# A change to a kernel

A Trainium2 kernel in raw Bass. Each change is traced through the code before it is run; then its result is given, and at the end why.

## The inputs

From the reference program:

~~~python
kernel_name = 'mk_xattn_ffn_d1_seqx_r4_23f5b4'
~~~

The reference program's inputs, by name, type and shape:

~~~text
x: float32 [4, 512, 512]
itok_BxS_13_99985: int32 [4, 512]
ctx_2048: float32 [4, 512, 512]
L0_ffn_w_gate: float32 [2048, 512]
L0_ffn_w_up: float32 [2048, 512]
L0_ffn_w_down: float32 [512, 2048]
L0_ffn_ln_weight: float32 [2048]
~~~

## The kernel

This version passes the check below. Parts that the changes do not touch are left out, as marked.

~~~python
from contextlib import ExitStack
import concourse.bass as bass
from concourse import mybir
ALU = mybir.AluOpType
ACT = mybir.ActivationFunctionType
AXX = mybir.AxisListType.X
F32 = mybir.dt.float32
F16 = mybir.dt.float16
BF16 = mybir.dt.bfloat16
I32 = mybir.dt.int32
ABSMAX = bass.bass_isa.ReduceOp.absmax
SUM = bass.bass_isa.ReduceOp.add
P = 128
ROUNDER = 1.5 * 2.0**23
LN_EPS = 1e-5
RMS_EPS = 1e-6
QUANT_EPS = 1e-5
QMAX = 127.0
VOCAB = 25000
XN_SCALE = 2.0**10
def routed_experts_then_quantised_ffn(
    nc: bass.Bass,
# ... lines 23 to 30 left out
):
    T, D = x.shape
    E = experts.shape[0]
    F = w_gate.shape[0]
    KC = D // P
    NT = T // P
    NX = E - 1
    NS = NX + NT
    CPP = T // P
    NC = F // D
    FK = F // P
    PER_EXPERT = VOCAB // E
    CE = 2 * KC * D
    WCH = 2048
    WN = D * F // P // WCH
    assert (T, D, E, F) == (2048, 512, 4, 2048) and experts.shape[1] == D and WN == 4
    ctx = ExitStack()
    with ctx:
        def sb(name, shape, dt):
            return ctx.enter_context(nc.sbuf_tensor(name, shape, dt))
        def sem(name):
            return ctx.enter_context(nc.semaphore(name))
        X1 = sb("X1", [P, NT * D], F32)
        CT = sb("CT", [P, E * CE], F16)
        WT = sb("WT", [P, 3 * D * F // P], BF16)
        STAGE = sb("STAGE", [P, 2 * WN * WCH], F32)
        xn = sb("xn", [P, D], F32)
        xhl = [sb(f"xhl{i}", [P, 2 * D], F16) for i in range(2)]
# ... lines 59 to 63 left out
        w_tern = sb("w_tern", [P, WCH], BF16)
# ... lines 65 to 70 left out
        C_SCALE, Z_SCALE, H_SCALE, Y_SCALE, IR, IB, RR, BB = (sc[:, i:i + 1] for i in range(8))
# ... lines 72 to 79 left out
        wmean = sb("wmean", [P, 3], F32)
        wscale = sb("wscale", [P, 3], F32)
        wq127 = sb("wq127", [P, 3], F32)
        up0, down0 = F * D // P, 2 * F * D // P
# ... lines 84 to 88 left out
        def start(cols, dt=F32):
            n = cols if dt in (F32, I32) else (cols + 1) // 2
            a = Wf[:, at[0]:at[0] + n]
            at[0] += n
            assert at[0] <= up0 // 2
            return a if dt == F32 else a.bitcast(dt)
        ident = start(P)
        ltri = start(P, BF16)
        ones = start(P, BF16)
        iota_i = start(P, I32)
        iota_p = start(P)
        iota_h = iota_p[:, 0:NT]
        tpos_i = start(CPP, I32)
        tpos = start(CPP)
        row_i = start(NT, I32)
        row = start(NT)
        tile0_i = start(NT + 1, I32)
        tile0 = start(NT + 1)
        tok = start(CPP, I32)
        PAD = CPP // 2
        ge = start(NX * CPP, BF16).rearrange("p (b c) -> p b c", b=NX)
# ... lines 110 to 116 left out
        rank = start(CPP)
        rank_i = start(CPP, I32)
        hi_i = start(CPP, I32)
        lo_i = start(CPP, I32)
        lo_hot = start(CPP * P, F16).rearrange("p (c l) -> p c l", c=CPP)
        hi_f = start(CPP * NT).rearrange("p (c h) -> p c h", c=CPP)
# ... lines 123 to 131 left out
        xsum = start(NX * 2)
        S1 = STAGE[:, WN * WCH:]
        lnw = S1[:, 0:F]
        h = S1[:, F:2 * F]
        q1x = S1[:, 2 * F:2 * F + D]
        xc = S1[:, 2 * F + D:2 * F + 2 * D]
        x_rest = S1[:, 2 * F + 2 * D:].bitcast(BF16)
        qx = [x_rest[:, i * D:(i + 1) * D] for i in range(2)]
        qxT = [x_rest[:, (2 + i) * D:(3 + i) * D].rearrange("p (k t) -> p k t", k=KC) for i in range(2)]
        S0 = STAGE[:, 0:WN * WCH]
        hw = [S0[:, i * F:(i + 1) * F] for i in range(2)]
        q1h = S0[:, 2 * F:3 * F]
# ... lines 144 to 149 left out
        g_b = [g_a[:, :], h_a[:, :]]
        oidx = sb("oidx", [P, 2], I32)
        stb = sb("stb", [P, 2, 6], F32)
        mvb = sb("mvb", [P, 2, 2], F32)
        sx = sb("sx", [P, 2, 10], F32)
        sh = sb("sh", [P, 2, 13], F32)
        psum = ctx.enter_context(nc.psum_tensor("psum", [P, 8 * 512], F32))
# ... lines 157 to 162 left out
        NB = len(ct_ps)
        tok_in = sem("tok_in")
        ctx_in = [sem(f"ctx_in{e}") for e in range(E)]
        x_in = [sem(f"x_in{s}") for s in range(NS)]
        w_in = [sem(f"w_in{c}") for c in range(3 * WN)]
        lnw_in = sem("lnw_in")
        consts = sem("consts")
        consts_f = sem("consts_f")
# ... lines 171 to 180 left out
        scale_ok = sem("scale_ok")
        ct_ps_ok = sem("ct_ps_ok")
        ct_hi = sem("ct_hi")
        ct_lo = sem("ct_lo")
# ... lines 185 to 188 left out
        xn_ok = sem("xn_ok")
        xh_ok = sem("xh_ok")
        xl_ok = sem("xl_ok")
        xT_ok = [sem(f"xT_ok{i}") for i in range(2)]
        z_ok = sem("z_ok")
        g_ok = sem("g_ok")
        h_ok = sem("h_ok")
        hh_ok = sem("hh_ok")
        hl_ok = sem("hl_ok")
        hT_ok = [sem(f"hT_ok{i}") for i in range(2)]
        y_ok = sem("y_ok")
        added = sem("added")
        merged = sem("merged")
        w_abs = sem("w_abs")
        w_tot = sem("w_tot")
        w_mul = sem("w_mul")
        w_mean = sem("w_mean")
        w_r1 = sem("w_r1")
        w_r2 = sem("w_r2")
        w_q = sem("w_q")
        wT_ok = sem("wT_ok")
        b_bn = sem("b_bn")
        b_mv = sem("b_mv")
        b_ve = sem("b_ve")
        b_r = sem("b_r")
        b_neg = sem("b_neg")
        b_xc = sem("b_xc")
        b_max = sem("b_max")
        b_inv = sem("b_inv")
        b_f = sem("b_f")
        b_a = sem("b_a")
        b_gu = sem("b_gu")
        b_q1 = sem("b_q1")
        b_q = sem("b_q")
# ... lines 223 to 242 left out
        res_ok = sem("res_ok")
        oidx_ok = sem("oidx_ok")
        out_ok = [sem(f"out_ok{i}") for i in range(2)]
        stood_apart = sem("stood_apart")
        block = ctx.enter_context(nc.Block())
        def w_chunk(c):
            a = (c % (2 * WN)) * WCH
            return STAGE[:, a:a + WCH]
        def w_dram(c):
            w, j = divmod(c, WN)
            if w < 2:
                return (w_gate, w_up)[w][j * D:(j + 1) * D, :].rearrange("(c p) h -> p c h", p=P)
            return w_down[j * P:(j + 1) * P, :]
        def x_rows(s):
            return x_extra[s] if s < NX else X1[:, (s - NX) * D:(s - NX + 1) * D]
        ABS = {3 + c: c for c in range(3 * WN)}
        QUANT = {7 + c: c for c in range(3 * WN)}
        EXPERT_ORDER = [1, 2, 3, 0]
        def live(u):
            return not isinstance(u, int) or 0 <= u < NT
        def past(u, n):
            return not isinstance(u, int) or u >= n
        def col(t, c, n=1):
            return t[:, c:c + n]
        def apart(eng, u):
            if not isinstance(u, int):
                eng.sem_inc(stood_apart, 1)
        @block.sync
        def _(sp):
            sp.dma_start(tok, token_ids.rearrange("(p c) -> p c", p=P)).then_inc(tok_in, 16)
            for e in EXPERT_ORDER:
                sp.dma_start(S1[:, e * KC * D:(e + 1) * KC * D].rearrange("p (j d) -> p j d", j=KC),
                             experts[e].rearrange("(j p) d -> p j d", p=P)).then_inc(ctx_in[e], 16)
            for c in range(WN):
                sp.dma_start(w_chunk(c).rearrange("p (c h) -> p c h", c=WCH // D), w_dram(c)).then_inc(w_in[c], 16)
            def slot_xT(s):
                sp.wait_ge(xh_ok, s + 1)
                sp.wait_ge(xl_ok, s + 1)
                if s >= 2:
                    sp.wait_ge(z_ok, s - 1)
                sp.dma_start_transpose(out=xT[s % 2][:, :, :], in_=xhl[s % 2][:, :]).then_inc(xT_ok[s % 2], 16)
            def slot_hT(s):
                sp.wait_ge(hh_ok, s + 1)
                sp.wait_ge(hl_ok, s + 1)
                if s >= 2:
                    sp.wait_ge(y_ok, s - 1)
                sp.dma_start_transpose(out=hT[s % 2][:, :, :], in_=hhl[s % 2][:, :]).then_inc(hT_ok[s % 2], 16)
            def weights_T(c):
                sp.wait_ge(w_q, c + 1)
                if c == 3 * WN - 2:
                    sp.wait_ge(merged, NX)
                sp.dma_start_transpose(
                    out=WT[:, c * WCH:(c + 1) * WCH].rearrange("p (b t) -> p b t", b=WCH // P),
                    in_=w_tern[:, :]).then_inc(wT_ok, 16)
            def tile_qxT(u, par):
                sp.wait_ge(b_q, u + 1)
                apart(sp, u)
                if past(u, 2):
                    sp.wait_ge(gu_ok, NC * (u - 1))
                    apart(sp, u)
                sp.dma_start_transpose(out=qxT[par], in_=qx[par]).then_inc(b_qT[par], 16)
            def tile_qT(u, par):
                sp.wait_ge(q_ok, u + 1)
                apart(sp, u)
                if past(u, 2):
                    sp.wait_ge(d_ok, u - 1)
                    apart(sp, u)
                else:
                    sp.wait_ge(y_ok, NS)
                sp.dma_start_transpose(out=qT[par], in_=qh).then_inc(qT_ok[par], 16)
            slot_xT(0)
            slot_xT(1)
            for t in range(NS + 1):
                if t < NS:
                    slot_hT(t)
                if t + 2 < NS:
                    slot_xT(t + 2)
                if t - 1 in QUANT:
                    weights_T(QUANT[t - 1])
            tile_qxT(0, 0)
            tile_qxT(1, 1)
            def step(u, par):
                if live(u + 2):
                    tile_qxT(u + 2, par)
                if live(u - 1):
                    tile_qT(u - 1, 1 - par)
            for u in range(2):
                step(u, u % 2)
            with sp.Fori(2, NT - 3, 2) as u:
                step(u, 0)
                step(u + 1, 1)
            for u in range(NT - 2, NT + 1):
                step(u, u % 2)
            for i in range(2):
                sp.wait_ge(out_ok[i], 16 * NT // 2)
        @block.gpsimd
        def _(pool):
            nc.gpsimd.memset(half_neg[:, :], -0.5).then_inc(consts, 1)
            nc.gpsimd.iota(tpos_i, [[1, CPP]], base=0, channel_multiplier=CPP).then_inc(consts, 1)
            nc.gpsimd.iota(iota_i, [[1, P]], base=0, channel_multiplier=0).then_inc(consts, 1)
            nc.gpsimd.iota(row_i, [[P, NT]], base=0, channel_multiplier=1).then_inc(consts, 1)
            nc.gpsimd.iota(tile0_i, [[P, NT + 1]], base=0, channel_multiplier=0).then_inc(consts, 1)
            nc.gpsimd.memset(ones, 1.0).then_inc(consts, 1)
            nc.gpsimd.memset(ltri, 1.0).then_inc(consts, 1)
            nc.gpsimd.memset(ident, 0.0).then_inc(consts, 1)
            pool.wait_ge(consts, 8)
            nc.gpsimd.affine_select(out=ltri, in_=ltri, compare_op=ALU.is_gt, fill=0.0, base=0,
                                    pattern=[[1, P]], channel_multiplier=-1).then_inc(consts, 1)
            nc.gpsimd.affine_select(out=ident, in_=ident, compare_op=ALU.not_equal, fill=1.0, base=0,
                                    pattern=[[-1, P]], channel_multiplier=1).then_inc(consts, 1)
            def gather(s):
                nc.gpsimd.indirect_dma_start(x_rows(s), None, x,
                                             bass.IndirectOffsetOnAxis(ap=idx[:, s:s + 1], axis=0)
                                             ).then_inc(x_in[s], 16)
            def slot_r(s):
                pool.wait_ge(ln_ve, s + 1)
                if s >= 4:
                    pool.wait_ge(xn_ok, s - 3)
                nc.gpsimd.tensor_tensor(col(rx, s % 4), col(ve, s % 4), half_neg[:, :], ALU.pow).then_inc(ln_r, 1)
            pool.wait_ge(idx_ok, 1)
            gather(0)
            gather(1)
            gather(2)
            pool.wait_ge(nsq_ok, E)
            nc.gpsimd.partition_all_reduce(nsq[:, 4:8], nsq[:, 0:4], P, ABSMAX).then_inc(nmax_ok, 1)
            gather(3)
            slot_r(0)
            gather(4)
            slot_r(1)
            gather(5)
            slot_r(2)
            gathered = [6]
            for t in range(NS + 1):
                if t + 3 < NS:
                    slot_r(t + 3)
                for _ in range(2):
                    if gathered[0] < NS:
                        gather(gathered[0])
                        gathered[0] += 1
                if t - 1 in QUANT:
                    c = QUANT[t - 1]
                    pool.wait_ge(w_r2, c + 1)
                    if c:
                        pool.wait_ge(wT_ok, 16 * c)
                    nc.gpsimd.tensor_scalar(w_tern[:, :], w_chunk(c), 1.0, -ROUNDER, ALU.mult, ALU.add).then_inc(w_q, 1)
                if t in QUANT:
                    c = QUANT[t]
                    w = c // WN
                    pool.wait_ge(w_mean, w + 1)
                    nc.gpsimd.tensor_scalar(w_chunk(c), w_chunk(c), col(wscale, w), ROUNDER,
                                            ALU.mult, ALU.add).then_inc(w_r1, 1)
                if t + 1 in QUANT and QUANT[t + 1] % WN == 0:
                    c = QUANT[t + 1]
                    pool.wait_ge(w_abs, c + WN)
                    nc.gpsimd.partition_all_reduce(wtot[:, c:c + WN], wsum[:, c:c + WN], P, SUM).then_inc(w_tot, 1)
            def x_scalars(u, par):
                pool.wait_ge(b_ve, u + 1)
                nc.gpsimd.tensor_tensor(sx[:, par, 1:2], sx[:, par, 0:1], half_neg[:, :], ALU.pow).then_inc(b_r, 1)
                pool.wait_ge(b_r, 2 * u + 1)
                apart(pool, u)
                nc.gpsimd.tensor_scalar(sx[:, par, 2:3], sx[:, par, 1:2], QMAX / QUANT_EPS, 0.0,
                                        ALU.mult, ALU.add).then_inc(b_r, 1)
            def x_steps(u, par):
                pool.wait_ge(b_max, u + 1)
                if past(u, 2):
                    pool.wait_ge(hb_ok, NC * (u - 1))
                apart(pool, u)
                nc.gpsimd.tensor_scalar(sx[:, par, 3:4], sx[:, par, 4:5], sx[:, par, 1:2], QUANT_EPS,
                                        ALU.mult, ALU.max).then_inc(b_a, 1)
                pool.wait_ge(b_a, u + 1)
                apart(pool, u)
                nc.gpsimd.tensor_scalar(sx[:, par, 6:8], wq127[:, 0:2], sx[:, par, 3:4], None,
                                        ALU.mult).then_inc(b_gu, 1)
            def weigh(u, par, c):
                pool.wait_ge(hb_ok, NC * u + c + 1)
                if past(u, 2):
                    pool.wait_ge(q1_ok, u - 1)
                nc.gpsimd.tensor_tensor(hw[par][:, c * D:(c + 1) * D], h[:, c * D:(c + 1) * D],
                                        lnw[:, c * D:(c + 1) * D], ALU.mult).then_inc(hw_ok, 1)
            def h_scalars(u, par):
                s = sh[:, par, :]
                pool.wait_ge(sq_ok, 2 * (u + 1))
                apart(pool, u)
                nc.gpsimd.tensor_scalar(s[:, 2:3], s[:, 0:1], s[:, 1:2], F * RMS_EPS, ALU.add, ALU.add).then_inc(p_v, 1)
                pool.wait_ge(p_v, u + 1)
                nc.gpsimd.tensor_tensor(s[:, 3:4], s[:, 2:3], half_neg[:, :], ALU.pow).then_inc(p_r, 1)
                pool.wait_ge(p_r, u + 1)
                apart(pool, u)
                nc.gpsimd.tensor_scalar(s[:, 4:5], s[:, 3:4], float(F) ** 0.5 * QMAX / QUANT_EPS, 0.0,
                                        ALU.mult, ALU.add).then_inc(p_rk, 1)
            def h_steps(u, par):
                s = sh[:, par, :]
                pool.wait_ge(v_m, u + 1)
                apart(pool, u)
                nc.gpsimd.tensor_scalar(s[:, 9:10], s[:, 7:8], s[:, 3:4], float(F) ** 0.5, ALU.mult, ALU.mult).then_inc(p_a, 1)
                pool.wait_ge(p_a, 2 * u + 1)
                apart(pool, u)
                nc.gpsimd.tensor_scalar(s[:, 10:11], s[:, 9:10], QUANT_EPS, 0.0, ALU.max, ALU.add).then_inc(p_a, 1)
                pool.wait_ge(p_a, 2 * u + 2)
                if past(u, 2):
                    pool.wait_ge(res_ok, u - 1)
                apart(pool, u)
                nc.gpsimd.tensor_scalar(s[:, 11:12], s[:, 10:11], wq127[:, 2:3], None, ALU.mult).then_inc(p_d, 1)
            def scatter(u, par):
                if past(u, 2):
                    pool.wait_ge(out_ok[par], (u - par) * 8)
                nc.gpsimd.tensor_copy(oidx[:, par:par + 1], idx[:, bass.ds(u + NX, 1)]).then_inc(oidx_ok, 1)
                pool.wait_ge(oidx_ok, u + 1)
                pool.wait_ge(res_ok, u + 1)
                apart(pool, u)
                nc.gpsimd.indirect_dma_start(out, bass.IndirectOffsetOnAxis(ap=oidx[:, par:par + 1], axis=0),
                                             res[par], None).then_inc(out_ok[par], 16)
            for u in range(2):
                x_scalars(u, u)
                x_steps(u, u)
            pool.wait_ge(lnw_in, 16)
            pool.wait_ge(w_q, 3 * WN)
            def step(u, par):
                if live(u):
                    weigh(u, par, 0)
                if live(u - 1):
                    h_steps(u - 1, 1 - par)
                if live(u):
                    weigh(u, par, 1)
                if live(u + 2):
                    x_scalars(u + 2, par)
                if live(u):
                    weigh(u, par, 2)
                if live(u + 2):
                    x_steps(u + 2, par)
                if live(u - 3):
                    scatter(u - 3, 1 - par)
                if live(u):
                    weigh(u, par, 3)
                    h_scalars(u, par)
# ... lines 478 to 485 left out
        def _(act):
            for n, e in enumerate(EXPERT_ORDER):
                act.wait_ge(ctx_in[e], 16)
                if n:
                    act.wait_ge(nsq_ok, n)
                nc.scalar.activation(CTf[:, 0:KC * D], S1[:, e * KC * D:(e + 1) * KC * D], ACT.Square,
                                     accum_out=col(nsq, e)).then_inc(nsq_ok, 1)
            act.wait_ge(scale_ok, 1)
            act.wait_ge(nsq_ok, E)
            def slot_xh(s):
                act.wait_ge(xn_ok, s + 1)
                if s >= 2:
                    act.wait_ge(xT_ok[s % 2], 16 * (s // 2))
                nc.scalar.activation(xhl[s % 2][:, 0:D], xn[:, :], ACT.Copy).then_inc(xh_ok, 1)
            for g in range(E * KC):
                e, k = EXPERT_ORDER[g // KC], g % KC
                act.wait_ge(ct_ps_ok, g + 1)
                a = e * CE + k * D
                nc.scalar.activation(CT[:, a:a + D], ct_ps[g % NB], ACT.Copy, scale=C_SCALE).then_inc(ct_hi, 1)
                if g in (4, 5):
                    slot_xh(g - 4)
            for c in range(WN, 2 * WN):
                act.dma_start(w_chunk(c).rearrange("p (c h) -> p c h", c=WCH // D), w_dram(c)).then_inc(w_in[c], 16)
            for t in range(NS):
                act.wait_ge(z_ok, t + 1)
                if t:
                    act.wait_ge(h_ok, t)
                nc.scalar.activation(g_a[:, :], z_ps[t % 2], ACT.Silu, scale=Z_SCALE).then_inc(g_ok, 1)
                if t + 2 < NS:
                    slot_xh(t + 2)
                act.wait_ge(h_ok, t + 1)
                if t >= 2:
                    act.wait_ge(hT_ok[t % 2], 16 * (t // 2))
                nc.scalar.activation(hhl[t % 2][:, 0:D], h_a[:, :], ACT.Copy).then_inc(hh_ok, 1)
                if t in ABS:
                    c = ABS[t]
                    act.wait_ge(w_in[c], 16)
                    if c:
                        act.wait_ge(w_abs, c)
                    nc.scalar.activation(w_junk, w_chunk(c), ACT.Abs, accum_out=col(wsum, c)).then_inc(w_abs, 1)
                if t - 2 in QUANT and QUANT[t - 2] < WN:
                    c = QUANT[t - 2]
                    act.wait_ge(w_q, c + 1)
                    act.dma_start(w_chunk(c + 2 * WN), w_dram(c + 2 * WN)).then_inc(w_in[c + 2 * WN], 16)
            act.wait_ge(w_q, 2 * WN)
            act.dma_start(lnw, ln_weight.partition_broadcast(P)).then_inc(lnw_in, 16)
            def tile_xc(u, par):
                act.wait_ge(b_neg, u + 1)
                if past(u, 1):
                    act.wait_ge(b_q1, u)
                nc.scalar.activation(xc, X1[:, bass.ds(u * D, D)], ACT.Identity, bias=sx[:, par, 5:6]).then_inc(b_xc, 1)
            def tile_qx(u, par):
                act.wait_ge(b_q1, u + 1)
                if past(u, 2):
                    act.wait_ge(b_qT[par], 8 * (u - par))
                nc.scalar.activation(qx[par], q1x, ACT.Copy, bias=-ROUNDER).then_inc(b_q, 1)
            def silu(u, par, c):
                act.wait_ge(gate_ok, NC * u + c + 1)
                if past(u, 1) or c >= 2:
                    act.wait_ge(hb_ok, NC * u + c - 1)
                nc.scalar.activation(g_b[c % 2], gate_ps[c % 2], ACT.Silu, scale=sx[:, par, 6:7]).then_inc(gs_ok, 1)
            def square(u, par, half):
                act.wait_ge(hb_ok, NC * u + 2 * (half + 1))
                if past(u, 1) or half:
                    act.wait_ge(sq_ok, 2 * u + half)
                if past(u, 2):
                    act.wait_ge(p_v, u - 1)
                nc.scalar.activation(junk, h[:, half * F // 2:(half + 1) * F // 2], ACT.Square,
                                     accum_out=sh[:, par, half:half + 1]).then_inc(sq_ok, 1)
            def tile_q(u, par):
                act.wait_ge(q1_ok, u + 1)
                if past(u, 1):
                    act.wait_ge(qT_ok[1 - par], 8 * (u + par))
                nc.scalar.activation(qh, q1h, ACT.Copy, bias=-ROUNDER).then_inc(q_ok, 1)
            act.wait_ge(hl_ok, NS)
            act.wait_ge(hh_ok, NS)
# ... lines 562 to 564 left out
            act.wait_ge(y_ok, NS)
            act.wait_ge(w_q, 3 * WN)
            def step(u, par):
                if live(u):
                    act.wait_ge(b_gu, u + 1)
                    silu(u, par, 0)
                if live(u - 1):
                    tile_q(u - 1, 1 - par)
                if live(u):
                    silu(u, par, 1)
                if live(u + 2):
                    tile_xc(u + 2, par)
                if live(u):
                    silu(u, par, 2)
                    square(u, par, 0)
                if live(u + 2):
                    tile_qx(u + 2, par)
                if live(u):
                    silu(u, par, 3)
                    square(u, par, 1)
# ... lines 585 to 592 left out
        def _(pe):
# ... lines 594 to 597 left out
            def transpose_group(g):
                e, k = EXPERT_ORDER[g // KC], g % KC
                if k == 0:
                    pe.wait_ge(ctx_in[e], 16)
                if g >= NB:
                    pe.wait_ge(ct_lo, g - NB + 1)
                for j in range(KC):
                    a = (e * KC + j) * D + k * P
                    last = nc.tensor.transpose(ct_ps[g % NB][:, j * P:(j + 1) * P], S1[:, a:a + P], ident)
                last.then_inc(ct_ps_ok, 1)
            for g in range(NB):
                transpose_group(g)
# ... lines 610 to 613 left out
            last.then_inc(inv_ok, 1)
            for g in range(NB, E * KC):
                transpose_group(g)
            pe.wait_ge(off_ok, 1)
            def product(ps, rows, off):
                n = 0
                for k in range(KC):
                    for part, cpart in ((0, 0), (0, 1), (1, 0)):
                        n += 1
                        last = nc.tensor.matmul(ps, rows[:, part * KC + k, :],
                                                CT[:, bass.ds(off + (cpart * KC + k) * D, D)],
                                                start=(n == 1), stop=(n == 3 * KC))
                return last
            def slot_z(s, par):
                off = pe.value_load(off_i[0:1, bass.ds(s, 1)], min_val=0, max_val=(E - 1) * CE)
                pe.wait_ge(xT_ok[par], 8 * (s - par) + 16)
                if past(s, 2):
                    pe.wait_ge(h_ok, s - 1)
                product(z_ps[par], xT[par], off).then_inc(z_ok, 1)
            def slot_y(s, par):
                off = pe.value_load(off_i[0:1, bass.ds(s, 1)], min_val=0, max_val=(E - 1) * CE)
                pe.wait_ge(hT_ok[par], 8 * (s - par) + 16)
                if past(s, 2):
                    pe.wait_ge(added, s - 1)
                product(y_ps[par], hT[par], off).then_inc(y_ok, 1)
            for t in range(5):
                if t <= 2:
                    pe.wait_ge(ct_lo, (2 * NB - 1, 2 * NB, E * KC)[t])
                slot_z(t, t % 2)
                if t >= 2:
# ... lines 644 to 651 left out
            def gate_up(u, par):
                pe.wait_ge(b_qT[par], 8 * (u - par) + 16)
                for c in range(NC):
                    for w, ps, done in ((0, gate_ps, gate_ok), (1, up_ps, gu_ok)):
                        if past(u, 1) or c >= 2:
                            pe.wait_ge(hb_ok, NC * u + c - 1)
                        block_w = WT[:, w * up0 + c * WCH:w * up0 + (c + 1) * WCH].rearrange(
                            "p (c k i) -> p k c i", c=WCH // D, k=KC)
                        for k in range(KC):
                            last = nc.tensor.matmul(ps[c % 2].rearrange("p (c i) -> p c i", i=P), qxT[par][:, k, :],
                                                    block_w[:, k, :, :], start=(k == 0), stop=(k == KC - 1))
                        last.then_inc(done, 1)
            def down(u, par):
                pe.wait_ge(qT_ok[par], 8 * (u - par) + 16)
                if past(u, 2):
                    pe.wait_ge(res_ok, u - 1)
                rows_w = WT[:, down0:].rearrange("p (c k i) -> p k c i", c=KC, k=FK)
                for k in range(FK):
                    last = nc.tensor.matmul(d_ps[par].rearrange("p (c i) -> p c i", i=P), qT[par][:, k, :],
                                            rows_w[:, k, :, :], start=(k == 0), stop=(k == FK - 1))
                last.then_inc(d_ok, 1)
            pe.wait_ge(wT_ok, 16 * 2 * WN)
            pe.wait_ge(w_abs, 3 * WN)
            for u in range(2):
                gate_up(u, u)
            pe.wait_ge(wT_ok, 16 * 3 * WN)
            pe.wait_ge(added, NS)
            for u in range(2, 4):
# ... lines 680 to 689 left out
        def _(dve):
            done = [0]
            def link(ins):
                done[0] += 1
                ins.then_inc(chain, 1)
                dve.wait_ge(chain, done[0])
            def bc(ap, n):
                return ap.unsqueeze(2).to_broadcast([P, ap.shape[1], n])
# ... lines 698 to 728 left out
            dve.wait_ge(chain, done[0])
            link(nc.vector.tensor_tensor(val[:, 0:NX, :], val[:, 0:NX, :], pg, ALU.subtract))
            link(nc.vector.tensor_tensor(dlt, val[:, 1:, :], val[:, 0:NX, :], ALU.subtract))
            link(nc.vector.tensor_tensor(dlt, dlt, ge, ALU.mult))
            link(nc.vector.tensor_tensor(rank, val[:, 0, :], dlt[:, 0, :], ALU.add))
# ... lines 734 to 753 left out
            dve.wait_ge(chain, done[0])
            link(nc.vector.tensor_tensor(hot, gt[:, :, 1:], gt[:, :, 0:NT], ALU.subtract))
            dve.wait_ge(inv_ok, 1)
            link(nc.vector.tensor_copy(inv_f, inv_ps[:, 0:NT]))
# ... lines 758 to 763 left out
            dve.wait_ge(nmax_ok, 1)
            link(nc.vector.tensor_reduce(sc[:, 0:1], nsq[:, 4:8], AXX, ALU.max))
            link(nc.vector.tensor_scalar(sc[:, 1:2], sc[:, 0:1], 2.0**-80, 2.0**80, ALU.max, ALU.min))
            b_int = sc[:, 1:2].bitcast(I32)
            nc.vector.tensor_scalar(bits[:, 0:1], b_int, 24, 23, ALU.logical_shift_right, ALU.logical_shift_left).then_inc(chain, 1)
            nc.vector.tensor_scalar(bits[:, 1:2], b_int, 23, 23, ALU.logical_shift_right, ALU.logical_shift_left).then_inc(chain, 1)
# ... lines 770 to 789 left out
            nc.vector.tensor_scalar(off_i[:, NX:], s1[0:1, :], float(CE), None, ALU.mult).then_inc(off_ok, 1)
            def group_lo(g):
                e, k = EXPERT_ORDER[g // KC], g % KC
                a = e * CE + k * D
                dve.wait_ge(ct_hi, g + 1)
                nc.vector.scalar_tensor_tensor(CT[:, a + KC * D:a + (KC + 1) * D], ct_ps[g % NB], C_SCALE,
                                               CT[:, a:a + D], ALU.mult, ALU.subtract).then_inc(ct_lo, 1)
            def slot_stats(s):
                dve.wait_ge(x_in[s], 16)
                if s >= 2:
                    dve.wait_ge(ln_mv, s - 1)
                nc.vector.bn_stats(st[:, s % 2, :], x_rows(s)).then_inc(ln_bn, 1)
                dve.wait_ge(ln_bn, s + 1)
                if s >= 4:
                    dve.wait_ge(xn_ok, s - 3)
                nc.vector.bn_aggr(mv[:, s % 4, :], st[:, s % 2, :]).then_inc(ln_mv, 1)
                dve.wait_ge(ln_mv, s + 1)
                if s >= 4:
                    dve.wait_ge(ln_r, s - 3)
                nc.vector.tensor_scalar(col(ve, s % 4), mv[:, s % 4, 1:2], LN_EPS, XN_SCALE**-2,
                                        ALU.add, ALU.mult).then_inc(ln_ve, 1)
            def slot_xn(s):
                dve.wait_ge(ln_r, s + 1)
                if s:
                    dve.wait_ge(xh_ok, s)
                    dve.wait_ge(xl_ok, s)
                nc.vector.tensor_scalar(xn[:, :], x_rows(s), mv[:, s % 4, 0:1], col(rx, s % 4),
                                        ALU.subtract, ALU.mult).then_inc(xn_ok, 1)
            def slot_xl(s):
                dve.wait_ge(xh_ok, s + 1)
                nc.vector.tensor_tensor(xhl[s % 2][:, D:], xn[:, :], xhl[s % 2][:, 0:D], ALU.subtract).then_inc(xl_ok, 1)
            def slot_add(s):
                dve.wait_ge(y_ok, s + 1)
                dve.wait_ge(xn_ok, s + 1)
                if s < NX:
                    nc.vector.tensor_scalar(y_extra[s], y_ps[s % 2], col(mask, s), None, ALU.mult).then_inc(added, 1)
                else:
                    nc.vector.scalar_tensor_tensor(x_rows(s), y_ps[s % 2], col(mask, s), x_rows(s),
                                                   ALU.mult, ALU.add).then_inc(added, 1)
            for g in range(2):
                group_lo(g)
            slot_stats(0)
            group_lo(2)
            group_lo(3)
            slot_xn(0)
            slot_stats(1)
            group_lo(4)
            slot_xl(0)
            slot_xn(1)
            group_lo(5)
            slot_stats(2)
            slot_xl(1)
            for g in range(6, E * KC):
                group_lo(g)
            link(nc.vector.tensor_tensor(t1, er, ei, ALU.subtract))
            nc.vector.tensor_scalar(hot[:, 0:NX - 1, :], er[:, 1:, :], -1.0, 1.0, ALU.mult, ALU.add).then_inc(chain, 1)
            nc.vector.tensor_tensor(s2, t1[:, 0, :], t1[:, 1, :], ALU.add).then_inc(chain, 1)
            done[0] += 2
            dve.wait_ge(chain, done[0])
            link(nc.vector.tensor_tensor(s2, s2, t1[:, 2, :], ALU.add))
            nc.vector.tensor_scalar(mask[:, NX:], s2, 0.0, Y_SCALE, ALU.is_equal, ALU.mult).then_inc(mask_ok, 1)
            link(nc.vector.tensor_tensor(t1[:, 0:NX - 1, :], t1[:, 0:NX - 1, :], hot[:, 0:NX - 1, :], ALU.mult))
            link(nc.vector.tensor_reduce(xsum[:, 0:NX], t1, AXX, ALU.add))
            nc.vector.tensor_scalar(mask[:, 0:NX], xsum[:, 0:NX], Y_SCALE, None, ALU.mult).then_inc(mask_ok, 1)
            link(nc.vector.tensor_scalar(gt, gt, -1.0, 1.0, ALU.mult, ALU.add))
            link(nc.vector.tensor_reduce(xsum[:, NX:], gt[:, :, 1:NT], AXX, ALU.add))
            link(nc.vector.tensor_scalar(tau_i[:, :], xsum[0:1, NX:], float(D), None, ALU.mult))
            dve.wait_ge(mask_ok, 2)
            for t in range(NS + 3):
                if t + 2 < NS:
                    slot_xn(t + 2)
                if t + 3 < NS:
                    slot_stats(t + 3)
                if t < NS:
                    dve.wait_ge(g_ok, t + 1)
                    if t:
                        dve.wait_ge(hh_ok, t)
                        dve.wait_ge(hl_ok, t)
                    nc.vector.scalar_tensor_tensor(h_a[:, :], z_ps[t % 2], H_SCALE, g_a[:, :],
                                                   ALU.mult, ALU.mult).then_inc(h_ok, 1)
                if t in QUANT:
                    c = QUANT[t]
                    dve.wait_ge(w_r1, c + 1)
                    nc.vector.tensor_scalar(w_chunk(c), w_chunk(c), ROUNDER + 1, ROUNDER - 1,
                                            ALU.min, ALU.max).then_inc(w_r2, 1)
                if t < NS:
                    dve.wait_ge(hh_ok, t + 1)
                    nc.vector.tensor_tensor(hhl[t % 2][:, D:], h_a[:, :], hhl[t % 2][:, 0:D], ALU.subtract).then_inc(hl_ok, 1)
                if t >= 3:
                    slot_add(t - 3)
                if t + 2 < NS:
                    slot_xl(t + 2)
                if t + 1 in QUANT and QUANT[t + 1] % WN == 0:
                    w = QUANT[t + 1] // WN
                    dve.wait_ge(w_tot, w + 1)
                    link(nc.vector.tensor_reduce(col(wmean, w), wtot[:, w * WN:(w + 1) * WN], AXX, ALU.add))
                    link(nc.vector.tensor_scalar(col(wmean, w), col(wmean, w), 1.0 / (D * F), QUANT_EPS,
                                                 ALU.mult, ALU.max))
                    link(nc.vector.tensor_scalar(col(wq127, w), col(wmean, w), 1.0 / QMAX, None, ALU.mult))
                    nc.vector.reciprocal(col(wscale, w), col(wmean, w)).then_inc(w_mean, 1)
                if t == NS - 2:
                    dve.wait_ge(xn_ok, NS)
                    dve.wait_ge(added, t - 2)
                    for b in range(NX):
                        if b:
                            dve.wait_ge(merged, b)
                        tau = dve.value_load(tau_i[0:1, b:b + 1], min_val=0, max_val=(NT - 1) * D)
# ... lines 897 to 913 left out
            def tile_round(u, par):
                dve.wait_ge(b_xc, u + 1)
                if past(u, 2):
                    dve.wait_ge(b_a, u - 1)
                nc.vector.tensor_reduce(sx[:, par, 4:5], xc, AXX, ALU.max, apply_absolute_value=True).then_inc(b_max, 1)
                dve.wait_ge(b_max, u + 1)
                nc.vector.reciprocal(sx[:, par, 8:9], sx[:, par, 4:5]).then_inc(b_inv, 1)
                dve.wait_ge(b_inv, u + 1)
                dve.wait_ge(b_r, 2 * (u + 1))
                nc.vector.tensor_scalar(sx[:, par, 9:10], sx[:, par, 8:9], QMAX, sx[:, par, 2:3],
                                        ALU.mult, ALU.min).then_inc(b_f, 1)
                dve.wait_ge(b_f, u + 1)
                if past(u, 1):
                    dve.wait_ge(b_q, u)
                nc.vector.tensor_scalar(q1x, xc, sx[:, par, 9:10], ROUNDER, ALU.mult, ALU.add).then_inc(b_q1, 1)
            def hidden(u, par, c):
                dve.wait_ge(gs_ok, NC * u + c + 1)
                dve.wait_ge(gu_ok, NC * u + c + 1)
                if past(u, 1):
                    dve.wait_ge(sq_ok, 2 * u - 1 + c // 2)
                    dve.wait_ge(hw_ok, NC * (u - 1) + c + 1)
                nc.vector.scalar_tensor_tensor(h[:, c * D:(c + 1) * D], up_ps[c % 2], sx[:, par, 7:8], g_b[c % 2],
                                               ALU.mult, ALU.mult).then_inc(hb_ok, 1)
            def hidden_max(u, par, half):
                dve.wait_ge(hw_ok, NC * u + 2 * (half + 1))
                if past(u, 2):
                    dve.wait_ge(v_m, u - 1)
                nc.vector.tensor_reduce(sh[:, par, 5 + half:6 + half], hw[par][:, half * F // 2:(half + 1) * F // 2],
                                        AXX, ALU.max, apply_absolute_value=True).then_inc(hm_ok, 1)
            def hidden_factor(u, par):
                s = sh[:, par, :]
                dve.wait_ge(hm_ok, 2 * (u + 1))
                if past(u, 2):
                    dve.wait_ge(p_a, 2 * (u - 1))
                nc.vector.tensor_tensor(s[:, 7:8], s[:, 5:6], s[:, 6:7], ALU.max).then_inc(v_m, 1)
                dve.wait_ge(v_m, u + 1)
                nc.vector.reciprocal(s[:, 8:9], s[:, 7:8]).then_inc(v_i, 1)
                dve.wait_ge(v_i, u + 1)
                dve.wait_ge(p_rk, u + 1)
                nc.vector.tensor_scalar(s[:, 12:13], s[:, 8:9], QMAX, s[:, 4:5], ALU.mult, ALU.min).then_inc(v_f, 1)
            def hidden_round(u, par):
                dve.wait_ge(v_f, u + 1)
                if past(u, 1):
                    dve.wait_ge(q_ok, u)
                nc.vector.tensor_scalar(q1h, hw[par], sh[:, par, 12:13], ROUNDER, ALU.mult, ALU.add).then_inc(q1_ok, 1)
            def result(u, par):
                dve.wait_ge(d_ok, u + 1)
                dve.wait_ge(p_d, u + 1)
                if past(u, 2):
                    dve.wait_ge(out_ok[par], 8 * (u - par))
                nc.vector.scalar_tensor_tensor(res[par], d_ps[par], sh[:, par, 11:12], X1[:, bass.ds(u * D, D)],
                                               ALU.mult, ALU.add).then_inc(res_ok, 1)
            dve.wait_ge(added, NS)
            dve.wait_ge(w_q, 2 * WN)
            for u in range(2):
                tile_stats(u, u)
                tile_round(u, u)
            dve.wait_ge(w_q, 3 * WN)
            dve.wait_ge(y_ok, NS)
            def step(u, par):
                if live(u - 3):
                    result(u - 3, 1 - par)
                if live(u - 1):
                    hidden_factor(u - 1, 1 - par)
                if live(u):
                    hidden(u, par, 0)
                if live(u - 1):
                    hidden_round(u - 1, 1 - par)
                if live(u):
                    hidden(u, par, 1)
                if live(u + 2):
                    tile_stats(u + 2, par)
                if live(u):
                    hidden(u, par, 2)
                    hidden_max(u, par, 0)
                if live(u + 2):
                    tile_round(u + 2, par)
                if live(u):
                    hidden(u, par, 3)
                    hidden_max(u, par, 1)
# ... lines 994 to 1000 left out
def kernel(x, itok_BxS_13_99985, ctx_2048, L0_ffn_w_gate, L0_ffn_w_up, L0_ffn_w_down, L0_ffn_ln_weight):
# ... lines 1002 to 1016 left out
    args = [nc.dram_tensor(n, a.shape, mybir.dt.from_np(a.dtype), kind="ExternalInput").ap() for n, a in arrays.items()]
    args.append(nc.dram_tensor("out_dram", rows.shape, mybir.dt.from_np(rows.dtype), kind="ExternalOutput").ap())
# ... lines 1019 to 1022 left out
~~~

## The check

Each version is built for the chip and then run in the instruction-level simulator with its race detector on. The run must end, and the outputs must be finite and agree with the reference within bounds. A version can fail by a data race, a semaphore race, a deadlock, NaN or inf, wrong values, a read of memory that it has not written, or a refusal by the build. The simulator fills memory that was never written with NaN and refuses most reads of bytes that still belong to an earlier tile.

## Change 1, to the kernel above

~~~diff
--- before.py
+++ after.py
@@ -203,8 +203,7 @@
         w_tot = sem("w_tot")
         w_mul = sem("w_mul")
         w_mean = sem("w_mean")
-        w_r1 = sem("w_r1")
-        w_r2 = sem("w_r2")
+        w_int = sem("w_int")
         w_q = sem("w_q")
         wT_ok = sem("wT_ok")
         b_bn = sem("b_bn")
@@ -255,8 +254,9 @@
             return w_down[j * P:(j + 1) * P, :]
         def x_rows(s):
             return x_extra[s] if s < NX else X1[:, (s - NX) * D:(s - NX + 1) * D]
-        ABS = {3 + c: c for c in range(3 * WN)}
-        QUANT = {7 + c: c for c in range(3 * WN)}
+        ABS = {1 + c: c for c in range(3 * WN)}
+        QUANT = {5 + c: c for c in range(3 * WN)}
+        LOAD = {c - 2: c for c in range(2, 2 * WN)} | {c - WN * 2 + 6: c for c in range(2 * WN, 3 * WN)}
         EXPERT_ORDER = [1, 2, 3, 0]
         def live(u):
             return not isinstance(u, int) or 0 <= u < NT
@@ -273,8 +273,15 @@
             for e in EXPERT_ORDER:
                 sp.dma_start(S1[:, e * KC * D:(e + 1) * KC * D].rearrange("p (j d) -> p j d", j=KC),
                              experts[e].rearrange("(j p) d -> p j d", p=P)).then_inc(ctx_in[e], 16)
-            for c in range(WN):
-                sp.dma_start(w_chunk(c).rearrange("p (c h) -> p c h", c=WCH // D), w_dram(c)).then_inc(w_in[c], 16)
+            def load(c, halves=(0, 1)):
+                for i in halves:
+                    if c < 2 * WN:
+                        part = slice(i * WCH // D // 2, (i + 1) * WCH // D // 2)
+                        to = w_chunk(c).rearrange("p (c h) -> p c h", h=D)[:, part, :]
+                        sp.dma_start(to, w_dram(c)[:, part, :]).then_inc(w_in[c], 16)
+                    else:
+                        part = slice(i * WCH // 2, (i + 1) * WCH // 2)
+                        sp.dma_start(w_chunk(c)[:, part], w_dram(c)[:, part]).then_inc(w_in[c], 16)
             def slot_xT(s):
                 sp.wait_ge(xh_ok, s + 1)
                 sp.wait_ge(xl_ok, s + 1)
@@ -310,15 +317,29 @@
                 else:
                     sp.wait_ge(y_ok, NS)
                 sp.dma_start_transpose(out=qT[par], in_=qh).then_inc(qT_ok[par], 16)
+            sp.wait_ge(x_in[2], 16)
+            load(0)
             slot_xT(0)
+            load(1)
             slot_xT(1)
             for t in range(NS + 1):
+                if t in LOAD:
+                    c = LOAD[t]
+                    if c == WN:
+                        sp.wait_ge(ct_ps_ok, E * KC)
+                    if c < 2 * WN:
+                        load(c, (0,))
+                if t + 2 < NS:
+                    slot_xT(t + 2)
+                if t in LOAD and LOAD[t] < 2 * WN:
+                    load(LOAD[t], (1,))
                 if t < NS:
                     slot_hT(t)
-                if t + 2 < NS:
-                    slot_xT(t + 2)
                 if t - 1 in QUANT:
                     weights_T(QUANT[t - 1])
+                if t in LOAD and LOAD[t] >= 2 * WN:
+                    load(LOAD[t])
+            sp.dma_start(lnw, ln_weight.partition_broadcast(P)).then_inc(lnw_in, 16)
             tile_qxT(0, 0)
             tile_qxT(1, 1)
             def step(u, par):
@@ -359,6 +380,9 @@
                 if s >= 4:
                     pool.wait_ge(xn_ok, s - 3)
                 nc.gpsimd.tensor_tensor(col(rx, s % 4), col(ve, s % 4), half_neg[:, :], ALU.pow).then_inc(ln_r, 1)
+            def slot_xl(s):
+                pool.wait_ge(xh_ok, s + 1)
+                nc.gpsimd.tensor_tensor(xhl[s % 2][:, D:], xn[:, :], xhl[s % 2][:, 0:D], ALU.subtract).then_inc(xl_ok, 1)
             pool.wait_ge(idx_ok, 1)
             gather(0)
             gather(1)
@@ -366,31 +390,29 @@
             pool.wait_ge(nsq_ok, E)
             nc.gpsimd.partition_all_reduce(nsq[:, 4:8], nsq[:, 0:4], P, ABSMAX).then_inc(nmax_ok, 1)
             gather(3)
+            gather(4)
             slot_r(0)
-            gather(4)
+            gather(5)
+            slot_xl(0)
             slot_r(1)
-            gather(5)
+            gather(6)
+            slot_xl(1)
             slot_r(2)
-            gathered = [6]
+            gathered = [7]
             for t in range(NS + 1):
                 if t + 3 < NS:
                     slot_r(t + 3)
-                for _ in range(2):
+                for _ in range(2 if t < 8 else 0):
                     if gathered[0] < NS:
                         gather(gathered[0])
                         gathered[0] += 1
-                if t - 1 in QUANT:
-                    c = QUANT[t - 1]
-                    pool.wait_ge(w_r2, c + 1)
-                    if c:
-                        pool.wait_ge(wT_ok, 16 * c)
-                    nc.gpsimd.tensor_scalar(w_tern[:, :], w_chunk(c), 1.0, -ROUNDER, ALU.mult, ALU.add).then_inc(w_q, 1)
+                if t + 2 < NS:
+                    slot_xl(t + 2)
                 if t in QUANT:
                     c = QUANT[t]
-                    w = c // WN
-                    pool.wait_ge(w_mean, w + 1)
-                    nc.gpsimd.tensor_scalar(w_chunk(c), w_chunk(c), col(wscale, w), ROUNDER,
-                                            ALU.mult, ALU.add).then_inc(w_r1, 1)
+                    pool.wait_ge(w_mean, c // WN + 1)
+                    nc.gpsimd.tensor_scalar(w_chunk(c).bitcast(I32), w_chunk(c), col(wscale, c // WN), 0.0,
+                                            ALU.mult, ALU.add).then_inc(w_int, 1)
                 if t + 1 in QUANT and QUANT[t + 1] % WN == 0:
                     c = QUANT[t + 1]
                     pool.wait_ge(w_abs, c + WN)
@@ -504,31 +526,23 @@
                 nc.scalar.activation(CT[:, a:a + D], ct_ps[g % NB], ACT.Copy, scale=C_SCALE).then_inc(ct_hi, 1)
                 if g in (4, 5):
                     slot_xh(g - 4)
-            for c in range(WN, 2 * WN):
-                act.dma_start(w_chunk(c).rearrange("p (c h) -> p c h", c=WCH // D), w_dram(c)).then_inc(w_in[c], 16)
             for t in range(NS):
+                if t + 2 < NS:
+                    slot_xh(t + 2)
                 act.wait_ge(z_ok, t + 1)
                 if t:
                     act.wait_ge(h_ok, t)
                 nc.scalar.activation(g_a[:, :], z_ps[t % 2], ACT.Silu, scale=Z_SCALE).then_inc(g_ok, 1)
-                if t + 2 < NS:
-                    slot_xh(t + 2)
                 act.wait_ge(h_ok, t + 1)
                 if t >= 2:
                     act.wait_ge(hT_ok[t % 2], 16 * (t // 2))
                 nc.scalar.activation(hhl[t % 2][:, 0:D], h_a[:, :], ACT.Copy).then_inc(hh_ok, 1)
                 if t in ABS:
                     c = ABS[t]
-                    act.wait_ge(w_in[c], 16)
+                    act.wait_ge(w_in[c], 32)
                     if c:
                         act.wait_ge(w_abs, c)
                     nc.scalar.activation(w_junk, w_chunk(c), ACT.Abs, accum_out=col(wsum, c)).then_inc(w_abs, 1)
-                if t - 2 in QUANT and QUANT[t - 2] < WN:
-                    c = QUANT[t - 2]
-                    act.wait_ge(w_q, c + 1)
-                    act.dma_start(w_chunk(c + 2 * WN), w_dram(c + 2 * WN)).then_inc(w_in[c + 2 * WN], 16)
-            act.wait_ge(w_q, 2 * WN)
-            act.dma_start(lnw, ln_weight.partition_broadcast(P)).then_inc(lnw_in, 16)
             def tile_xc(u, par):
                 act.wait_ge(b_neg, u + 1)
                 if past(u, 1):
@@ -815,9 +829,6 @@
                     dve.wait_ge(xl_ok, s)
                 nc.vector.tensor_scalar(xn[:, :], x_rows(s), mv[:, s % 4, 0:1], col(rx, s % 4),
                                         ALU.subtract, ALU.mult).then_inc(xn_ok, 1)
-            def slot_xl(s):
-                dve.wait_ge(xh_ok, s + 1)
-                nc.vector.tensor_tensor(xhl[s % 2][:, D:], xn[:, :], xhl[s % 2][:, 0:D], ALU.subtract).then_inc(xl_ok, 1)
             def slot_add(s):
                 dve.wait_ge(y_ok, s + 1)
                 dve.wait_ge(xn_ok, s + 1)
@@ -834,11 +845,9 @@
             slot_xn(0)
             slot_stats(1)
             group_lo(4)
-            slot_xl(0)
+            group_lo(5)
             slot_xn(1)
-            group_lo(5)
             slot_stats(2)
-            slot_xl(1)
             for g in range(6, E * KC):
                 group_lo(g)
             link(nc.vector.tensor_tensor(t1, er, ei, ALU.subtract))
@@ -867,18 +876,18 @@
                         dve.wait_ge(hl_ok, t)
                     nc.vector.scalar_tensor_tensor(h_a[:, :], z_ps[t % 2], H_SCALE, g_a[:, :],
                                                    ALU.mult, ALU.mult).then_inc(h_ok, 1)
-                if t in QUANT:
-                    c = QUANT[t]
-                    dve.wait_ge(w_r1, c + 1)
-                    nc.vector.tensor_scalar(w_chunk(c), w_chunk(c), ROUNDER + 1, ROUNDER - 1,
-                                            ALU.min, ALU.max).then_inc(w_r2, 1)
+                if t >= 3:
+                    slot_add(t - 3)
                 if t < NS:
                     dve.wait_ge(hh_ok, t + 1)
                     nc.vector.tensor_tensor(hhl[t % 2][:, D:], h_a[:, :], hhl[t % 2][:, 0:D], ALU.subtract).then_inc(hl_ok, 1)
-                if t >= 3:
-                    slot_add(t - 3)
-                if t + 2 < NS:
-                    slot_xl(t + 2)
+                if t - 1 in QUANT:
+                    c = QUANT[t - 1]
+                    dve.wait_ge(w_int, c + 1)
+                    if c:
+                        dve.wait_ge(wT_ok, 16 * c)
+                    nc.vector.tensor_scalar(w_tern[:, :], w_chunk(c).bitcast(I32), 1.0, -1.0,
+                                            ALU.min, ALU.max).then_inc(w_q, 1)
                 if t + 1 in QUANT and QUANT[t + 1] % WN == 0:
                     w = QUANT[t + 1] // WN
                     dve.wait_ge(w_tot, w + 1)
~~~

### Trace

1. The hunks, in order.
- Semaphores: `w_r1`, `w_r2` are replaced by `w_int`.
- Tables: `ABS` starts at t=1, `QUANT` at t=5. `LOAD` maps t=0..5 to chunks 2..7 and t=6..9 to chunks 8..11.
- SP: `load(c, halves)` writes `w_chunk(c)` in STAGE in two DMAs, each adding 16 to `w_in[c]`.
- SP: waits on `x_in[2]` before the loop and on `ct_ps_ok` in it, puts `slot_xT` before `slot_hT`, and takes over the `lnw` DMA.
- Pool: gains `slot_xl` (`xhl`, `xn`, `xh_ok`, `xl_ok`), gathers are reordered, and the quantise becomes an in-place write through `bitcast(I32)`.
- ACT: loses its weight and `lnw` DMAs and their `w_q` waits, moves `slot_xh` to the loop head, waits `w_in[c]` 32.
- DVE: loses `slot_xl`, moves `slot_add`, and now writes `w_tern` from the I32 view.

2. Numbers: NT=16, NX=3, NS=19, WN=4. Chunks 0..3 and 8..11 are S0, chunks 4..7 are S1. QUANT covers t=5..16 and ABS t=1..12. Gathers: 7 before the loop, then 2 per trip, so 7..18 are issued by t=5, inside `t < 8`.

3. Do chunks 4..7 overwrite expert data in S1 too early? PE reads S1 in 16 transpose groups, and at t=2 SP has `sp.wait_ge(ct_ps_ok, E * KC)`, which is 16. ACT also reads S1 in the four `Square` activations. SP has passed `slot_xT(0)`, which waits `xh_ok` 1, and ACT issues `slot_xh(0)` after `act.wait_ge(nsq_ok, E)`. Both readers are ordered before the load.

4. Do chunks 8..11 overwrite chunks 0..3 too early? The removed `act.wait_ge(w_q, c + 1)` needs a replacement. At t=6, `weights_T(QUANT[5])` waits `w_q` 1 and `load(8)` follows it. At t=9, `weights_T(3)` waits `w_q` 4 before `load(11)`. The DVE read that raises `w_q` follows `w_int`, then `w_mean`, `w_tot` and `pool.wait_ge(w_abs, c + WN)`, so ACT's read of the chunk is covered too.

5. The `lnw` DMA writes S1[:, 0:2048], which is chunk 4. It follows `weights_T(11)` at t=17, with `w_q` 12, which is stronger than the removed `w_q` 8.

6. Two DMAs now share `w_in[c]`. The Trainium skill, "DMA: Bandwidth & Descriptors", warns that with two DMAs in flight on one semaphore a partial count can pass early. The only printed wait is `act.wait_ge(w_in[c], 32)`, the full sum of both. Different chunks use different semaphores. No partial count is waited on.

7. `slot_xl` on Pool has only SBUF operands. Does it overwrite `xhl[s % 2][:, D:]` while the transpose of slot s-2 reads it? It waits `xh_ok` s+1, and `slot_xh(s)` waits `xT_ok[s % 2]` at `16 * (s // 2)` first. Its read of `xn` follows `xn_ok` s+1 through the same chain. `slot_xn(s+1)` waits both `xh_ok` and `xl_ok` at s+1 before rewriting `xn`.

8. `w_tern`: DVE waits `w_int` c+1 and `wT_ok` 16c before writing, and SP waits `w_q` c+1. The next transpose cannot issue until the previous one has fully completed, so `wT_ok` has one DMA in flight at a time.

9. Deadlock in the prologue? Pool's `slot_r(0)` needs DVE `slot_stats(0)`, after `group_lo(0..1)`, which need ACT g=0,1. `slot_xl(0)` needs ACT's `slot_xh(0)` at g=4, which needs `slot_xn(0)`, placed after `group_lo(3)`. `slot_xn(1)` sits after `group_lo(5)`. It needs ACT g=5's copy, issued before `slot_xh(1)`, and `ln_r` 2 from Pool's `slot_r(1)`, which follows `slot_xl(0)` and needs `slot_stats(1)`, already issued. `slot_r(2)` needs `slot_stats(2)`, directly after. The PE groups up to g=5 need at most `ct_lo` of earlier groups. No cycle appears.

10. Deadlock in the loop, trip t? DVE `slot_xn(t+2)` needs `ln_r` t+3 and `xl_ok` t+2, both from Pool trip t-1. ACT `slot_xh(t+2)` needs that and `xT_ok` of slot t, issued by SP at trip t-2. Pool `slot_r(t+3)` needs DVE `slot_stats(t+3)` of trip t, whose gather was issued earlier. SP `slot_xT(t+2)` needs `xl_ok` t+3 from Pool trip t and `z_ok` t+1. PE's printed order is `slot_z(t)` and then, for t >= 2, a left-out step. If that step is `slot_y(t-2)`, `slot_z(t)` follows `slot_y(t-3)`, which needs `hT` of slot t-3 from SP trip t-3. `slot_y(s)` also waits `added` s-1, made at DVE trip s+1, where `slot_add(s-2)` needs `y_ok` s-1 and `xn_ok` s-1, the latter from DVE's own earlier `slot_xn`. Lines 644 to 651 are left out.

11. The weight chain. Pool t=4 waits `w_abs` 4 (ACT t=4, chunk 3 loaded at SP t=1), after its own `slot_xl(6)`. ACT t=4 needs `h_ok` 5 from DVE t=4, which precedes DVE's `w_tot` wait at the end of t=4. Pool t=8 needs ABS of chunk 7 at ACT t=8, loaded at SP t=5. ABS of chunk 8 at ACT t=9 needs `load(8)` at SP t=6, behind `w_q` 1 from DVE t=6, behind `w_int` 1 from Pool t=5. Pool t=12 needs ABS 11 at ACT t=12, loaded at SP t=9. All dependencies point backwards.

12. The `merged` wait. `weights_T(10)` waits `merged` 3 and now runs at SP t=16, since QUANT[15]=10. It ran at t=18 before. DVE merges under `if t == NS - 2`, t=17, a condition the diff leaves alone. Does DVE reach that block without SP passing t=16?

13. DVE trip 17 in order: `h_ok`, `slot_add(14)`, `hl_ok`, then `t - 1 in QUANT` with QUANT[16]=11. There it runs `dve.wait_ge(wT_ok, 16 * c)` with c=11, which is 176. That count needs eleven transposes, chunks 0..10, and `weights_T` is the only printed incrementer of `wT_ok`. Chunk 10's transpose stands behind `sp.wait_ge(merged, NX)`. The merge block comes later in the same DVE trip. So `wT_ok` stays at 160, DVE waits for 176, and SP waits for `merged` 3 with the merge block not yet entered.

14. Could `merged` be raised elsewhere? The increments lie in left-out lines 897 to 913. The printed `for b in range(NX): if b: dve.wait_ge(merged, b)` ties them to this block's trips, which DVE cannot enter. In the passing code the `wT_ok` 160 wait for chunk 10 and the 176 wait for chunk 11 were on Pool at t=18 and t=19, and DVE's chunk-11 step came at t=18, after the merge, so no cycle existed there.

15. Values: the fp32 to int32 conversion replaces the ROUNDER trick. The Trainium skill does not say how GpSimd rounds on that conversion. It would matter only for finished outputs.

16. Weighing: the new buffer accesses are closed by waits in steps 3 to 8. The rounding mode is a possible fault but lies after completion. The cycle between DVE's `wT_ok` 176 wait at t=17 and SP's `merged` wait at t=16 holds on every schedule. The forecast is a deadlock at that point.

Verdict before the run: it deadlocks (chance of passing: 3 in 100).

### Result

The version deadlocked.

~~~text
DeadlockException: Deadlock detected!
simulate(): machine quiescent with 14 timeline(s) still parked — deadlock:
  Core 0: DVE waits for SP, SP waits for DVE.
  The program has branches, so an instruction said to be still to come may never run.
  Core 0: DVE is stuck at I-3568 (TensorScalarPtr, kernel.py:889): wT_ok (Sem178) is 160 and must be >= 176. SP I-245 (DmaTransposeAnt, kernel.py:301) would add 16, but SP is stuck at it; 1 more instruction would add to it.
  Core 0: SP is stuck at I-245 (DmaTransposeAnt, kernel.py:301): merged (Sem171) is 0 and must be >= 3. DVE I-3580 (TensorTensor
~~~

## Trying a fix

Step 13 found this cycle, chunk numbers included: DVE at `wT_ok` 160 against 176, SP at `merged` 0 against 3. Running `weights_T(10)` in trip 16 requires the merge in trip 16 too. `slot_xn(18)` and `slot_add(13)` are already issued there, meeting `xn_ok` 19 and `added` 14.

~~~diff
--- before.py
+++ after.py
@@ -877,4 +877,6 @@
                     nc.vector.scalar_tensor_tensor(h_a[:, :], z_ps[t % 2], H_SCALE, g_a[:, :],
                                                    ALU.mult, ALU.mult).then_inc(h_ok, 1)
+                if t == NS - 2:
+                    dve.wait_ge(merged, NX)
                 if t >= 3:
                     slot_add(t - 3)
@@ -897,5 +899,5 @@
                     link(nc.vector.tensor_scalar(col(wq127, w), col(wmean, w), 1.0 / QMAX, None, ALU.mult))
                     nc.vector.reciprocal(col(wscale, w), col(wmean, w)).then_inc(w_mean, 1)
-                if t == NS - 2:
+                if t == NS - 3:
                     dve.wait_ge(xn_ok, NS)
                     dve.wait_ge(added, t - 2)
~~~

In trip 16 DVE raises `w_q` to 11 and then merges, so SP can issue chunk 10's transpose and trip 17 gets `wT_ok` 176. `slot_add(14)` now follows the merge and may touch the same X1 tile, hence the added wait on `merged`. Swapping these two additions can change only rounding. The merge body is not printed, and the int32 rounding that the deadlock hid is now tested, so some risk remains. Chance of passing: 82 in 100.

The patched version passed the check.

The run confirms that with the merge in trip 16 both waits are met and the outputs agree in the simulator; the patched version was not run on a chip. It cures the fault and keeps the change's schedule, but gives up having `slot_add(14)` ahead of the merge. The try said that the merge had to move to trip 16, which is too strict: by the printed lines it only has to stand before DVE's `wT_ok` 176 wait, so a place in trip 17 after `slot_add(14)` and ahead of that wait would also break this cycle; no run tested that. No run tested `dve.wait_ge(merged, NX)` alone, so its need is not proven; it may add more order than needed, as the merge body is left out.

## Why change 1 failed

The rule comes from the code and the message confirms it: an engine cannot wait on a count that depends on its own later instruction. In the original kernel the `wT_ok` waits for the `w_tern` writes stood on Pool. DVE's `w_r1` 11 wait at t=17 needed only Pool's `wT_ok` 144 wait, so DVE could enter the merge block before the count of 176 that needs chunk 10's transpose. A chip would hang too: the Trainium skill, "Debugging Trainium Hangs", names unsatisfiable semaphore waits as a cause of hangs.

The trace in hindsight. Steps 12 and 13 decided it, and both hold.

Step 14 rested on left-out lines for the increments of `merged`; the message names DVE I-3580, a `TensorTensor`, as it breaks off, and the run with the merge block one trip earlier passed, which bears the step out. Step 10 guessed PE's left-out order. Step 15's int32 rounding doubt: the patched version keeps that conversion and agrees in the simulator; on a chip it was not run.

To carry over. When a step that carries a wait moves to another engine, or its trip table shifts, follow the awaited count back through the special-case waits of its producer (here `merged`) and check that no increment they need stands later in the waiting engine's own stream.
